# A change to a kernel

A Trainium2 kernel in raw Bass. Each change is traced through the code before it is run; then its result is given, and at the end why.

## The inputs

From the reference program:

~~~python
kernel_name = 'mk_dlrm_tower_d1_rec_r8_5defe3'
~~~

The reference program's inputs, by name, type and shape:

~~~text
r_bottom_output: float32 [512, 128]
ids: int32 [512, 26]
tbl_0: float32 [125000, 128]
tbl_1: float32 [12500, 128]
tbl_2: float32 [1000, 128]
tbl_3: float32 [12500, 128]
tbl_4: float32 [12500, 128]
tbl_5: float32 [1000, 128]
tbl_6: float32 [12500, 128]
tbl_7: float32 [12500, 128]
tbl_8: float32 [1250, 128]
tbl_9: float32 [1000, 128]
tbl_10: float32 [12500, 128]
tbl_11: float32 [1000, 128]
tbl_12: float32 [1250, 128]
tbl_13: float32 [1000, 128]
tbl_14: float32 [1250, 128]
tbl_15: float32 [12500, 128]
tbl_16: float32 [1250, 128]
tbl_17: float32 [12500, 128]
tbl_18: float32 [1000, 128]
tbl_19: float32 [1250, 128]
tbl_20: float32 [1000, 128]
tbl_21: float32 [1250, 128]
tbl_22: float32 [1000, 128]
tbl_23: float32 [1000, 128]
tbl_24: float32 [1250, 128]
tbl_25: float32 [1250, 128]
W_top1: float32 [479, 512]
b_top1: float32 [512]
W_top2: float32 [512, 256]
b_top2: float32 [256]
W_top3: float32 [256, 1]
~~~

## The kernel

This version passes the check below.

~~~python
from contextlib import ExitStack
import concourse.bass as bass
from concourse import mybir
FP32 = mybir.dt.float32
FP32R = mybir.dt.float32r
INT32 = mybir.dt.int32
ALU = mybir.AluOpType
ACT = mybir.ActivationFunctionType
def feature_slots(small, first_half, F):
    always = [f for f in range(1, F) if f not in small]
    return [0] + always + small[first_half:] + small[:first_half]
def triangle(F, CH):
    rows = [F - 1 - CH * m for m in range(F // CH)]
    return rows, [sum(rows[:m]) for m in range(len(rows))]
def dlrm_program(nc, bottom_t, ids, ids_t, tables, small, first_half, w1_pairs, w1_bottom, b1, W2, b2, W3, y_out):
    P = 128
    D, B = bottom_t.shape
    TABLES = len(tables)
    F = TABLES + 1
    TILES = B // P
    FS = 32
    GS = P // FS
    GROUPS = P // GS
    H1, H2 = W2.shape
    N1, N2 = H1 // P, H2 // P
    NR = 8
    Q = tables[small[0] - 1].shape[0] // NR
    assert all(tables[f - 1].shape[0] == NR * Q for f in small)
    PLAIN = 2
    HB = B // 2
    TH = TILES // 2
    lookups = [(0, j) for j in range(first_half)]
    lookups += [(1, j) for j in (*range(PLAIN, len(small)), *range(PLAIN))]
    LK = len(lookups)
    half_done = [first_half - 1, LK - 1]
    def splits(q):
        return q >= PLAIN and lookups[q][1] not in [j for _, j in lookups[PLAIN:q]]
    def splits_by(q):
        return sum(splits(i) for i in range(q + 1))
    loads = [q for q in range(LK) if q < PLAIN or splits(q)]
    WB = 3
    def split_no(j):
        return next(splits_by(q) for q in range(PLAIN, LK) if lookups[q][1] == j)
    def by_act(q):
        return 1 + q % 2 if splits(q) else 2
    def chunks_a(q):
        return sum(by_act(i) for i in range(q))
    def chunks_v(q):
        return NR * q - chunks_a(q)
    RA, RV = 6, 14
    RI = 5
    slots = feature_slots(small, first_half, F)
    slot_of = {f: s for s, f in enumerate(slots)}
    TU = 4
    def gathered(t):
        return slots[1:F - (first_half if t < TH else len(small))]
    def xunits(t):
        g = gathered(t)
        return [g[i:i + TU] for i in range(0, len(g), TU)]
    place = {f: k for k, f in enumerate(gathered(0))}
    GB = 4
    GU = 2 * GB
    NG = GROUPS // GU
    last = TILES - 1
    FR = 3
    CH = 3
    rows, first_row = triangle(F, CH)
    KZ = sum(rows)
    PACKS = len(rows)
    WEIGHTS = 6
    def xposes(t, u0=0, u1=F):
        return [("xpose", t, u) for u in range(u0, min(u1, len(xunits(t))))]
    def grams(t):
        return [("gram", NG * t + v) for v in range(NG)]
    def smalls(q0, q1):
        return [("small", q) for q in range(q0, q1)]
    def woven(steps, others, start=0):
        out = []
        others = list(others)
        for n, x in enumerate(steps[:-1]):
            out.append(x)
            if n >= start and others:
                out.append(others.pop(0))
        return out + others + steps[-1:]
    def named(text):
        kinds = {"s": "small", "g": "gram", "a": "layer 1", "b": "layer 2", "c": "layer 3"}
        return [("xpose", int(w[1]), int(w[2])) if w[0] == "x" else (kinds[w[0]], int(w[1:])) for w in text.split()]
    plan = named("""s0 s1 s2 x00 s3 x01 s4 x02 s5 x03 s6 x04
g0 g1 x10 g2 g3 x11 s7 s8 x12 s9 s10 x13 a0 s11 x14 b0 g4 x20 c0 s12 g5 s13 g6 x21 g7 s14 x22 x23 x24
g8 g9 x30 g10 g11 a1 x31 b1 x32 c1 x33 x34 g12 g13 g14 g15 a2 b2 c2 a3 b3 c3""")
    xsteps = [x for x in plan if x[0] in ("small", "xpose")]
    def copier(x):
        return "dve" if x[0] == "xpose" and x[1] and x[2] % 2 else "act"
    def copies_by(engine, x):
        return sum(copier(y) == engine for y in xsteps[:xsteps.index(x) + 1])
    def fills(x):
        return sum(y[0] != "small" for y in xsteps[:xsteps.index(x) + 1])
    ctx = ExitStack()
    with ctx:
        def sb(name, shape, dt=FP32):
            return ctx.enter_context(nc.sbuf_tensor(name, shape, dt))
        def pb(name, shape):
            return ctx.enter_context(nc.psum_tensor(name, shape, FP32))
        def sem(name):
            return ctx.enter_context(nc.semaphore(name))
        idx = sb("idx", [P, TILES, TABLES], INT32)
        ident = sb("ident", [P, P])
        row_int = sb("row_int", [P, NR], INT32)
        row = sb("row", [P, NR])
        minus_row = sb("minus_row", [P, NR])
        feat = sb("feat", [P, 2, len(gathered(0)), D])
        whole = sb("whole", [Q, WB, NR, D])
        hi = sb("hi", [Q, len(small), NR, D], FP32R)
        lo = sb("lo", [Q, len(small), NR, D], FP32R)
        ids_all = sb("ids_all", [Q, RI, HB], INT32)
        distance = sb("distance", [Q, HB])
        onehot_a = sb("onehot_a", [Q, RA, HB], FP32R)
        onehot_v = sb("onehot_v", [Q, RV, HB], FP32R)
        featT = sb("featT", [D, FR * P, FS])
        bottomT = sb("bottomT", [D, B])
        z = sb("z", [F, F, P])
        zT = sb("zT", [P, 2, CH, P])
        w1z = sb("w1z", [KZ, CH, H1])
        w1b = sb("w1b", [D, H1])
        w2 = sb("w2", [P, N1, H2])
        w3 = sb("w3", [P, N2])
        b1c = sb("b1c", [P, N1])
        b2c = sb("b2c", [P, N2])
        h1 = sb("h1", [P, N1, P])
        h2 = sb("h2", [P, N2, P])
        y = sb("y", [1, B])
        psX = [pb(f"psX{i}", [P, TU, P]) for i in range(2)]
        psG = [pb(f"psG{i}", [P, 2, 512]) for i in range(2)]
        psL = [pb(f"psL{i}", [P, 4, P]) for i in range(2)]
        idx_in = sem("idx_in")
        bottom_in = sem("bottom_in")
        rows_in = [[sem(f"rows_in_{t}_{u}") for u in range(len(xunits(t)))] for t in range(TILES)]
        whole_in = [sem(f"whole_in_{i}") for i in range(WB)]
        ids_in = [sem(f"ids_in_{i}") for i in range(RI)]
        weights_in = sem("weights_in")
        ident_zeroed = sem("ident_zeroed")
        ident_made = sem("ident_made")
        row_numbered = sem("row_numbered")
        row_made = sem("row_made")
        pads_zeroed = sem("pads_zeroed")
        hi_made = sem("hi_made")
        lo_made = sem("lo_made")
        distance_made = sem("distance_made")
        onehot_a_made = sem("onehot_a_made")
        onehot_v_made = sem("onehot_v_made")
        onehot_a_used = sem("onehot_a_used")
        onehot_v_used = sem("onehot_v_used")
        xfilled = sem("xfilled")
        xcopied_a = sem("xcopied_a")
        xcopied_v = sem("xcopied_v")
        gram_done = sem("gram_done")
        zcopied_a = sem("zcopied_a")
        zcopied_v = sem("zcopied_v")
        packed = [sem(f"packed_{i}") for i in range(2)]
        packed_by_pool = sem("packed_by_pool")
        l1_done = sem("l1_done")
        h1_a = sem("h1_a")
        h1_v = sem("h1_v")
        l2_done = sem("l2_done")
        h2_a = sem("h2_a")
        h2_v = sem("h2_v")
        l3_done = sem("l3_done")
        y_made = sem("y_made")
        y_out_done = sem("y_out_done")
        xcopied = {"act": xcopied_a, "dve": xcopied_v}
        block = ctx.enter_context(nc.Block())
        def gram_block(n, s):
            v = psG[n % 2][FS * s:FS * s + F, :, 0:GB * GS * F]
            return v.rearrange("i k (g s j) -> i s j k g", g=GB, s=GS)[:, s]
        def z_block(n, s):
            b0 = GS * GU * (n % NG)
            v = z[:, :, b0:b0 + GS * GU].rearrange("i j (k g s) -> i s j k g", k=2, s=GS)
            return v[:, s]
        def tileT(t):
            b0 = P * ((t + 1) % FR)
            return featT[:, b0:b0 + P, :]
        def pack(eng, t, m, done):
            eng.dma_start(zT[first_row[m]:first_row[m] + rows[m], t % 2, :, :],
                          z[CH * m + 1:F, CH * m:CH * m + CH, :]).then_inc(done, 16)
        POOL_PACKS = 3
        @block.sync
        def _(sp):
            def load_ids(q):
                h, j = lookups[q]
                if q >= RI:
                    sp.wait_ge(onehot_a_made, chunks_a(q - RI + 1))
                    sp.wait_ge(onehot_v_made, chunks_v(q - RI + 1))
                sp.dma_start(ids_all[:, q % RI], ids_t[small[j] - 1:small[j], HB * h:HB * (h + 1)].to_broadcast([Q, HB])
                             ).then_inc(ids_in[q % RI], 16)
            def load_small(q):
                l = loads.index(q)
                if l >= WB:
                    before = loads[l - WB]
                    if before < PLAIN:
                        sp.wait_ge(onehot_a_used, chunks_a(before + 1))
                        sp.wait_ge(onehot_v_used, chunks_v(before + 1))
                    else:
                        sp.wait_ge(lo_made, splits_by(before))
                sp.dma_start(whole[:, l % WB], tables[small[lookups[q][1]] - 1].rearrange("(q r) d -> q r d", r=NR)
                             ).then_inc(whole_in[l % WB], 16)
            sp.dma_start(idx[:], ids.rearrange("(t p) f -> p t f", p=P)).then_inc(idx_in, 16)
            for j in range(2):
                load_ids(j)
                load_small(j)
            load_small(2)
            for q in range(2, RI):
                load_ids(q)
            sp.dma_start(bottomT[:], bottom_t).then_inc(bottom_in, 16)
            WEIGHT_LOADS = [
                (w1z[:], w1_pairs.rearrange("(c p) n -> p c n", c=CH)),
                (w1b[:], w1_bottom),
                (w2[:], W2.rearrange("(k p) n -> p k n", p=P)),
                (w3[:], W3.rearrange("(k p) o -> p (k o)", p=P)),
                (b1c[:], b1.rearrange("(k p) -> p k", p=P)),
                (b2c[:], b2.rearrange("(k p) -> p k", p=P)),
            ]
            WEIGHTS_AFTER = first_half - 3
            def pack_tile(t):
                sp.wait_ge(zcopied_a, 2 * NG * (t + 1))
                sp.wait_ge(zcopied_v, 2 * NG * (t + 1))
                if t >= 2:
                    sp.wait_ge(l1_done, N1 * (t - 1))
                for m in range(POOL_PACKS if t == last else 0, PACKS):
                    pack(sp, t, m, packed[t % 2])
            for kind, *at in plan:
                if kind == "small":
                    q = at[0]
                    if q + WB in loads:
                        load_small(q + WB)
                    if q + RI < LK:
                        load_ids(q + RI)
                    if q == WEIGHTS_AFTER:
                        with nc.allow_non_contiguous_dma(reason="a bias or a weight column over partitions"):
                            for dst, src in WEIGHT_LOADS:
                                sp.dma_start(dst, src).then_inc(weights_in, 16)
                elif kind == "gram" and at[0] % NG == NG - 1:
                    pack_tile(at[0] // NG)
            sp.wait_ge(y_made, TILES)
            sp.dma_start(y_out.rearrange("b o -> o b"), y[0:1, :]).then_inc(y_out_done, 16)
            sp.wait_ge(y_out_done, 16)
        @block.gpsimd
        def _(pool):
            nc.gpsimd.memset(ident[:], 0.0).then_inc(ident_zeroed, 1)
            nc.gpsimd.iota(row_int[:], pattern=[[1, NR]], base=0, channel_multiplier=NR).then_inc(row_numbered, 1)
            pool.wait_ge(ident_zeroed, 1)
            nc.gpsimd.affine_select(out=ident[:], in_=ident[:], compare_op=ALU.not_equal, fill=1.0, base=0,
                                    pattern=[[-1, P]], channel_multiplier=1).then_inc(ident_made, 1)
            pool.wait_ge(idx_in, 16)
            for t in range(TILES):
                for u, unit in enumerate(xunits(t)):
                    if t >= 2:
                        pool.wait_ge(xfilled, fills(("xpose", t - 2, u)))
                    for f in unit:
                        nc.gpsimd.indirect_dma_start(
                            feat[:, t % 2, place[f], :], None, tables[f - 1],
                            bass.IndirectOffsetOnAxis(idx[:, t, f - 1:f], 0)).then_inc(rows_in[t][u], 16)
            pool.wait_ge(zcopied_a, 2 * NG * TILES)
            pool.wait_ge(zcopied_v, 2 * NG * TILES)
            pool.wait_ge(l1_done, N1 * (last - 1))
            for m in range(POOL_PACKS):
                pack(pool, last, m, packed_by_pool)
        @block.tensor
        def _(pe):
            def x_free(n):
                if n >= 2:
                    before = xsteps[n - 2]
                    pe.wait_ge(xcopied[copier(before)], copies_by(copier(before), before))
            def look_up(n, q):
                x_free(n)
                h, j = lookups[q]
                out = psX[n % 2][:, 0:TH, :].rearrange("d t b -> d (t b)")
                if q < PLAIN:
                    pe.wait_ge(whole_in[q % WB], 16)
                else:
                    pe.wait_ge(hi_made, split_no(j))
                    pe.wait_ge(lo_made, split_no(j))
                ca = by_act(q)
                for r in range(NR):
                    if r < ca:
                        k = chunks_a(q) + r
                        onehot, made, used = onehot_a[:, k % RA, :], onehot_a_made, onehot_a_used
                    else:
                        k = chunks_v(q) + r - ca
                        onehot, made, used = onehot_v[:, k % RV, :], onehot_v_made, onehot_v_used
                    pe.wait_ge(made, k + 1)
                    if q < PLAIN:
                        done = nc.tensor.matmul(out, whole[:, q % WB, r, :], onehot.bitcast(FP32),
                                                start=(r == 0), stop=(r == NR - 1))
                    else:
                        nc.tensor.matmul(out, hi[:, j, r, :], onehot, start=(r == 0), stop=False)
                        done = nc.tensor.matmul(out, lo[:, j, r, :], onehot, start=False, stop=(r == NR - 1))
                    done.then_inc(used, 1)
            def transpose(n, t, u):
                x_free(n)
                pe.wait_ge(rows_in[t][u], 16 * len(xunits(t)[u]))
                for k, f in enumerate(xunits(t)[u]):
                    done = nc.tensor.transpose(psX[n % 2][:, k, :], feat[:, t % 2, place[f], :], ident[:])
                done.then_inc(xfilled, 1)
            def gram(n):
                t, v = n // NG, n % NG
                if v == 0:
                    newest = ("xpose", t, len(xunits(t)) - 1)
                    pe.wait_ge(xcopied_a, max(copies_by("act", newest),
                                              copies_by("act", ("small", half_done[t // TH]))))
                    if copies_by("dve", newest):
                        pe.wait_ge(xcopied_v, copies_by("dve", newest))
                if n == 0:
                    pe.wait_ge(pads_zeroed, 1)
                if n >= 2:
                    pe.wait_ge(zcopied_a, 2 * (n - 1))
                    pe.wait_ge(zcopied_v, 2 * (n - 1))
                for g in range(GU):
                    b = GS * (GU * v + g)
                    four = tileT(t)[:, b:b + GS, :]
                    done = nc.tensor.matmul(psG[n % 2][:, g // GB, (g % GB) * GS * F:(g % GB + 1) * GS * F],
                                            four.rearrange("d s f -> d (s f)"), four[:, :, 0:F],
                                            start=True, stop=True)
                done.then_inc(gram_done, 1)
            def layer_1(t):
                if t == 0:
                    pe.wait_ge(weights_in, 16 * WEIGHTS)
                if t >= 1:
                    pe.wait_ge(h2_v, t)
                    pe.wait_ge(y_made, t)
                mine = POOL_PACKS if t == last else 0
                pe.wait_ge(packed[t % 2], 16 * (PACKS * (t // 2 + 1) - mine))
                if mine:
                    pe.wait_ge(packed_by_pool, 16 * mine)
                h1_read = (h1_a, h1_v)
                for o in range(N1):
                    if o >= 2:
                        pe.wait_ge(h1_read[o % 2], 2 * t + o // 2)
                    out = psL[o % 2][:, o // 2, :]
                    for c in range(CH):
                        nc.tensor.matmul(out, w1z[:, c, P * o:P * (o + 1)], zT[0:KZ, t % 2, c, :],
                                         start=(c == 0), stop=False)
                    nc.tensor.matmul(out, w1b[:, P * o:P * (o + 1)], bottomT[:, P * t:P * (t + 1)],
                                     start=False, stop=True).then_inc(l1_done, 1)
            def layer_2(t):
                pe.wait_ge(h1_a, 2 * (t + 1))
                for o in range(N2):
                    for c in range(N1):
                        if (o, c) == (0, N1 - 1):
                            pe.wait_ge(h1_v, 2 * (t + 1))
                        elif (o, c) == (0, 1):
                            pe.wait_ge(h1_v, 2 * t + 1)
                        done = nc.tensor.matmul(psL[o][:, 2, :], w2[:, c, P * o:P * (o + 1)],
                                                h1[:, c, :], start=(c == 0), stop=(c == N1 - 1))
                    done.then_inc(l2_done, 1)
            def layer_3(t):
                for c, ready in enumerate((h2_a, h2_v)):
                    pe.wait_ge(ready, t + 1)
                    done = nc.tensor.matmul(psL[0][0:1, 3, :], w3[:, c:c + 1], h2[:, c, :],
                                            start=(c == 0), stop=(c == N2 - 1))
                done.then_inc(l3_done, 1)
            pe.wait_ge(ident_made, 1)
            for kind, *at in plan:
                if kind == "small":
                    look_up(xsteps.index((kind, *at)), *at)
                elif kind == "xpose":
                    transpose(xsteps.index((kind, *at)), *at)
                elif kind == "gram":
                    gram(*at)
                elif kind == "layer 1":
                    layer_1(*at)
                elif kind == "layer 2":
                    layer_2(*at)
                else:
                    layer_3(*at)
        def copy_rows(eng_copy, t, u):
            k, s0 = len(xunits(t)[u]), slot_of[xunits(t)[u][0]]
            n = xsteps.index(("xpose", t, u))
            return eng_copy(tileT(t)[:, :, s0:s0 + k],
                            psX[n % 2][:, 0:k, :].rearrange("d f b -> d b f"))
        @block.scalar
        def _(act):
            def split_high(q):
                l, j = loads.index(q), lookups[q][1]
                act.wait_ge(whole_in[l % WB], 16 * (l // WB + 1))
                nc.scalar.activation(hi[:, j], whole[:, l % WB], ACT.Copy).then_inc(hi_made, 1)
            def make_onehot(q):
                act.wait_ge(ids_in[q % RI], 16 * (q // RI + 1))
                for r in range(by_act(q)):
                    k = chunks_a(q) + r
                    if k:
                        act.wait_ge(onehot_a_made, k)
                    nc.scalar.activation(distance[:], ids_all[:, q % RI], ACT.Abs,
                                         bias=minus_row[0:Q, r:r + 1]).then_inc(distance_made, 1)
                    act.wait_ge(distance_made, k + 1)
                    if k >= RA:
                        act.wait_ge(onehot_a_used, k - RA + 1)
                    nc.scalar.activation(onehot_a[:, k % RA, :], distance[:], ACT.Relu, bias=1.0,
                                         scale=-1.0).then_inc(onehot_a_made, 1)
            def copy_looked_up(q):
                h, j = lookups[q]
                n = xsteps.index(("small", q))
                act.wait_ge(onehot_v_used, chunks_v(q + 1))
                t = TH * h
                if q == first_half:
                    act.wait_ge(gram_done, NG * (t + TH - FR))
                b0 = P * ((t + 1) % FR)
                nc.scalar.activation(featT[:, b0:b0 + HB, slot_of[small[j]]],
                                     psX[n % 2][:, 0:TH, :].rearrange("d t b -> d (t b)"),
                                     ACT.Copy).then_inc(xcopied_a, 1)
            def copy_transposed(t, u):
                n = xsteps.index(("xpose", t, u))
                act.wait_ge(xfilled, fills(("xpose", t, u)))
                if u == 0:
                    act.wait_ge(bottom_in, 16)
                    nc.scalar.activation(tileT(t)[:, :, slot_of[0]], bottomT[:, P * t:P * (t + 1)], ACT.Copy)
                copy_rows(lambda out, in_: nc.scalar.activation(out, in_, ACT.Copy), t, u).then_inc(xcopied_a, 1)
            def copy_gram(n):
                t = n // NG
                if t and n % NG == 0:
                    act.wait_ge(packed[(t - 1) % 2], 16 * PACKS * ((t + 1) // 2))
                act.wait_ge(gram_done, n + 1)
                for s in (0, 1):
                    nc.scalar.activation(z_block(n, s), gram_block(n, s), ACT.Copy).then_inc(zcopied_a, 1)
            def layer_1(t):
                if t == 0:
                    act.wait_ge(weights_in, 16 * WEIGHTS)
                for o in (0, 2):
                    act.wait_ge(l1_done, N1 * t + o + 1)
                    nc.scalar.activation(h1[:, o, :], psL[0][:, o // 2, :], ACT.Relu,
                                         bias=b1c[:, o:o + 1]).then_inc(h1_a, 1)
            def layer_2(t):
                act.wait_ge(l2_done, N2 * t + 1)
                nc.scalar.activation(h2[:, 0, :], psL[0][:, 2, :], ACT.Relu, bias=b2c[:, 0:1]).then_inc(h2_a, 1)
            def layer_3(t):
                act.wait_ge(l3_done, t + 1)
                nc.scalar.activation(y[0:1, P * t:P * (t + 1)], psL[0][0:1, 3, :], ACT.Copy).then_inc(y_made, 1)
            act.wait_ge(row_made, 2)
            make_onehot(0)
            make_onehot(1)
            for kind, *at in plan:
                if kind == "small":
                    q, = at
                    if q + 2 < LK and splits(q + 2):
                        split_high(q + 2)
                    if q + 2 < LK:
                        make_onehot(q + 2)
                    copy_looked_up(q)
                elif kind == "xpose":
                    if copier((kind, *at)) == "act":
                        copy_transposed(*at)
                elif kind == "gram":
                    copy_gram(*at)
                elif kind == "layer 1":
                    layer_1(*at)
                elif kind == "layer 2":
                    layer_2(*at)
                else:
                    layer_3(*at)
        @block.vector
        def _(dve):
            def split_low(q):
                j = lookups[q][1]
                dve.wait_ge(hi_made, splits_by(q))
                nc.vector.tensor_tensor(lo[:, j], whole[:, loads.index(q) % WB], hi[:, j], ALU.subtract
                                        ).then_inc(lo_made, 1)
            def prepare(q):
                if splits(q):
                    split_low(q)
                dve.wait_ge(ids_in[q % RI], 16 * (q // RI + 1))
                for r in range(by_act(q), NR):
                    k = chunks_v(q) + r - by_act(q)
                    if k >= RV:
                        dve.wait_ge(onehot_v_used, k - RV + 1)
                    nc.vector.tensor_scalar(onehot_v[:, k % RV, :], ids_all[:, q % RI], row[0:Q, r:r + 1],
                                            None, ALU.is_equal).then_inc(onehot_v_made, 1)
            def copy_transposed(t, u):
                dve.wait_ge(xfilled, fills(("xpose", t, u)))
                copy_rows(nc.vector.tensor_copy, t, u).then_inc(xcopied_v, 1)
            def copy_gram(n):
                t = n // NG
                if t and n % NG == 0:
                    dve.wait_ge(packed[(t - 1) % 2], 16 * PACKS * ((t + 1) // 2))
                dve.wait_ge(gram_done, n + 1)
                for s in (2, 3):
                    nc.vector.tensor_copy(z_block(n, s), gram_block(n, s)).then_inc(zcopied_v, 1)
            def layer_1(t):
                if t == 0:
                    dve.wait_ge(weights_in, 16 * WEIGHTS)
                for o in (1, 3):
                    dve.wait_ge(l1_done, N1 * t + o + 1)
                    nc.vector.tensor_scalar(h1[:, o, :], psL[1][:, o // 2, :], b1c[:, o:o + 1], 0.0,
                                            ALU.add, ALU.max).then_inc(h1_v, 1)
            def layer_2(t):
                dve.wait_ge(l2_done, N2 * t + 2)
                nc.vector.tensor_scalar(h2[:, 1, :], psL[1][:, 2, :], b2c[:, 1:2], 0.0,
                                        ALU.add, ALU.max).then_inc(h2_v, 1)
            dve.wait_ge(row_numbered, 1)
            nc.vector.tensor_copy(row[:], row_int[:]).then_inc(row_made, 1)
            dve.wait_ge(row_made, 1)
            nc.vector.tensor_scalar(minus_row[:], row[:], -1.0, None, ALU.mult).then_inc(row_made, 1)
            nc.vector.memset(featT[:, :, F:FS], 0.0).then_inc(pads_zeroed, 1)
            prepare(0)
            for kind, *at in plan:
                if kind == "small":
                    if at[0] + 1 < LK:
                        prepare(at[0] + 1)
                elif kind == "xpose":
                    if copier((kind, *at)) == "dve":
                        copy_transposed(*at)
                elif kind == "gram":
                    copy_gram(*at)
                elif kind == "layer 1":
                    layer_1(*at)
                elif kind == "layer 2":
                    layer_2(*at)
def kernel(**inputs):
    import numpy as _np
    import concourse.bacc as _bacc
    from concourse import mybir as _mybir
    from concourse.bass_utils import run_bass_kernel_spmd as _run
    nc = _bacc.Bacc("TRN2", target_bir_lowering=False, num_devices=1)
    F = 1 + inputs["ids"].shape[1]
    table_names = [f"tbl_{i}" for i in range(F - 1)]
    small = [f for f in range(1, F) if inputs[table_names[f - 1]].shape[0] == 1000][:8]
    first_half = 7
    W1 = _np.asarray(inputs["W_top1"])
    slots, CH = feature_slots(small, first_half, F), 3
    rows, first_row = triangle(F, CH)
    w1_pairs = _np.zeros((CH, sum(rows), W1.shape[1]), W1.dtype)
    for i in range(F):
        for j in range(i + 1, F):
            f, g = sorted((slots[i], slots[j]))
            pair = f * (F - 1) - f * (f - 1) // 2 + g - f - 1
            w1_pairs[i % CH, first_row[i // CH] + j - (CH * (i // CH) + 1)] = W1[pair]
    laid_out = {
        "bottom_t": _np.asarray(inputs["r_bottom_output"]).T,
        "ids": inputs["ids"],
        "ids_t": _np.asarray(inputs["ids"]).T,
        "w1_pairs": w1_pairs.reshape(-1, W1.shape[1]),
        "w1_bottom": W1[F * (F - 1) // 2:],
        "b1": inputs["b_top1"], "W2": inputs["W_top2"], "b2": inputs["b_top2"], "W3": inputs["W_top3"],
        **{name: inputs[name] for name in table_names},
    }
    arrays, args = {}, {}
    for name, value in laid_out.items():
        a = _np.ascontiguousarray(value)
        arrays[f"in_{name}"] = a
        args[name] = nc.dram_tensor(f"in_{name}", a.shape, _mybir.dt.from_np(a.dtype), kind="ExternalInput").ap()
    y = nc.dram_tensor("out_y", (inputs["ids"].shape[0], 1), _mybir.dt.float32, kind="ExternalOutput").ap()
    dlrm_program(nc, args["bottom_t"], args["ids"], args["ids_t"], [args[n] for n in table_names], small, first_half,
                 args["w1_pairs"], args["w1_bottom"], args["b1"], args["W2"], args["b2"], args["W3"], y)
    r = _run(nc, [arrays], core_ids=[0])
    return r.results[0]["out_y"]
~~~

## The check

Each version is built for the chip and then run in the instruction-level simulator with its race detector on. The run must end, and the outputs must be finite and agree with the reference within bounds. A version can fail by a data race, a semaphore race, a deadlock, NaN or inf, wrong values, a read of memory that it has not written, or a refusal by the build. The simulator fills memory that was never written with NaN and refuses most reads of bytes that still belong to an earlier tile.

## Change 1, to the kernel above

~~~diff
--- before.py
+++ after.py
@@ -26,7 +26,7 @@
     NR = 8
     Q = tables[small[0] - 1].shape[0] // NR
     assert all(tables[f - 1].shape[0] == NR * Q for f in small)
-    PLAIN = 2
+    PLAIN = 1
     HB = B // 2
     TH = TILES // 2
     lookups = [(0, j) for j in range(first_half)]
@@ -38,7 +38,7 @@
     def splits_by(q):
         return sum(splits(i) for i in range(q + 1))
     loads = [q for q in range(LK) if q < PLAIN or splits(q)]
-    WB = 3
+    WB = 4
     def split_no(j):
         return next(splits_by(q) for q in range(PLAIN, LK) if lookups[q][1] == j)
     def by_act(q):
@@ -47,8 +47,8 @@
         return sum(by_act(i) for i in range(q))
     def chunks_v(q):
         return NR * q - chunks_a(q)
-    RA, RV = 6, 14
-    RI = 5
+    RA, RV = 6, 12
+    RI = 4
     slots = feature_slots(small, first_half, F)
     slot_of = {f: s for s, f in enumerate(slots)}
     TU = 4
@@ -142,6 +142,7 @@
         ident_made = sem("ident_made")
         row_numbered = sem("row_numbered")
         row_made = sem("row_made")
+        minus_row_made = sem("minus_row_made")
         pads_zeroed = sem("pads_zeroed")
         hi_made = sem("hi_made")
         lo_made = sem("lo_made")
@@ -204,12 +205,9 @@
                 sp.dma_start(whole[:, l % WB], tables[small[lookups[q][1]] - 1].rearrange("(q r) d -> q r d", r=NR)
                              ).then_inc(whole_in[l % WB], 16)
             sp.dma_start(idx[:], ids.rearrange("(t p) f -> p t f", p=P)).then_inc(idx_in, 16)
-            for j in range(2):
-                load_ids(j)
-                load_small(j)
-            load_small(2)
-            for q in range(2, RI):
+            for q in range(WB):
                 load_ids(q)
+                load_small(q)
             sp.dma_start(bottomT[:], bottom_t).then_inc(bottom_in, 16)
             WEIGHT_LOADS = [
                 (w1z[:], w1_pairs.rearrange("(c p) n -> p c n", c=CH)),
@@ -434,7 +432,9 @@
             def layer_3(t):
                 act.wait_ge(l3_done, t + 1)
                 nc.scalar.activation(y[0:1, P * t:P * (t + 1)], psL[0][0:1, 3, :], ACT.Copy).then_inc(y_made, 1)
-            act.wait_ge(row_made, 2)
+            act.wait_ge(row_numbered, 1)
+            nc.scalar.activation(minus_row[:], row_int[:], ACT.Copy, scale=-1.0).then_inc(minus_row_made, 1)
+            act.wait_ge(minus_row_made, 1)
             make_onehot(0)
             make_onehot(1)
             for kind, *at in plan:
@@ -497,7 +497,6 @@
             dve.wait_ge(row_numbered, 1)
             nc.vector.tensor_copy(row[:], row_int[:]).then_inc(row_made, 1)
             dve.wait_ge(row_made, 1)
-            nc.vector.tensor_scalar(minus_row[:], row[:], -1.0, None, ALU.mult).then_inc(row_made, 1)
             nc.vector.memset(featT[:, :, F:FS], 0.0).then_inc(pads_zeroed, 1)
             prepare(0)
             for kind, *at in plan:
~~~

### Trace

1. The diff, hunk by hunk.
- `PLAIN = 2` becomes 1: `lookups`, `splits`, `loads`, `by_act`, chunk counts.
- `WB = 3` becomes 4: slots of `whole`, semaphores `whole_in`.
- `RA, RV = 6, 14` becomes 6, 12, and `RI = 5` becomes 4: `onehot_v`, `ids_all`, `ids_in`.
- A new semaphore `minus_row_made`.
- The SP prologue becomes one loop over `range(WB)` that loads ids and a table.
- ScalarE makes `minus_row` from `row_int`, instead of waiting for `row_made` at 2.
- VectorE loses its `minus_row` instruction.

2. Derived tables. The plan gives TILES = 4, so B = 512 and HB = 256; LK = 15. With PLAIN = 1 the lookups are (0,0)..(0,6), then (1,1)..(1,7), then (1,0). `splits(q)` holds for q = 1..6, for q = 13 (j = 7) and for q = 14 (j = 0, since `lookups[1:14]` holds no j = 0). That is eight splits. `loads` = [0,1,2,3,4,5,6,13,14]. `by_act` is 2,2,1,2,1,2,1 for q = 0..6, then 2 for q = 7..13, and 1 for q = 14.

3. Does `whole` with four slots get overwritten too early? The prologue loads l = 0..3. At small 0, `load_small(4)` takes slot 0 after `onehot_a_used` ≥ 2 and `onehot_v_used` ≥ 6, so lookup 0 is finished. At small 1, q = 5 takes slot 1 after `lo_made` ≥ 1; at small 2, q = 6 takes slot 2 after `lo_made` ≥ 2. At small 9, q = 13 is l = 7, slot 3, after `lo_made` ≥ 3; at small 10, q = 14 is l = 8, slot 0, after `lo_made` ≥ 4, the count of q = 4. Each count names the right VectorE subtraction, whose own wait is on ScalarE's `hi_made`. The slot arithmetic holds, provided each split really takes place.

4. Is each ids row loaded once, and before its reader? The prologue covers q = 0..3, equal to RI = 4; small 0..10 load q = 4..14. `load_ids(4)` waits for `chunks_a(1)` = 2 and `chunks_v(1)` = 6 made chunks, so both readers of slot 0 are finished. `ids_in[q % RI]` is awaited at 16, 32, 48 and 64 with the same formula, and one load per slot is in flight. This closes.

5. Does `RV = 12` block? Lookups 0 and 1 need 6 + 6 = 12 VectorE chunks, which fit. `prepare(2)` needs chunks 12..18 and waits for `onehot_v_used` ≥ 1 up to 7. Those uses come from lookups 0 and 1, whose chunks are already written. No cycle arises from the ring.

6. Is `minus_row` safe? `act.wait_ge(row_numbered, 1)` orders the Pool iota before the read; ScalarE takes an int32 SBUF input, scales by -1 and writes fp32. `act.wait_ge(minus_row_made, 1)` precedes `make_onehot(0)`, whose bias reads it. VectorE makes only `row`, and waits for `row_made` ≥ 1 before `prepare(0)`. ScalarE no longer needs `row_made`, and both readers leave `row_int` unwritten. This closes.

7. Space, since transposes and lookups fill 128 partitions of `psX`, D = 128; H1 = 512, H2 = 256. Bytes per partition: idx 416, ident 512, three rows 96, feat 19456, whole 16384, hi and lo 65536, ids 4096, distance 1024, onehots 6144 + 12288, featT 49152, bottomT 2048, z 13824, zT 3072, w1z 6144, w1b 2048, w2 4096, w3 and biases 32, h1 2048, h2 1024, y 2048. The sum is 211488 against about 212992 (208 KiB, as the Trainium skill's SBUF page gives it). It fits.

8. Who writes `hi[:, 1]`? With PLAIN = 1, q = 1 now splits and j = 1 has a slot in `hi`. The only writer of `hi` is `split_high(q)`, and its only call is `if q + 2 < LK and splits(q + 2): split_high(q + 2)` inside the plan loop, with q from 0. The arguments are therefore 2, 3, 4, 5, 6, 13 and 14. Before the loop stand only `make_onehot(0)` and `make_onehot(1)`. So `split_high(1)` is never issued, and no other line writes `hi[:, 1]`.

9. What does the VectorE side do about it? After `prepare(0)`, small 0 calls `prepare(1)`, and `splits(1)` is true, so `split_low(1)` is issued. It waits `hi_made` ≥ `splits_by(1)` = 1. ScalarE's `split_high(2)` at small 0 raises `hi_made` to 1, needing only `whole_in[2]` ≥ 16, which the prologue's third load supplies. So the wait passes, with the increment of another split. The subtraction then reads `whole[:, 1]`, which `split_low` itself never waits for, and `hi[:, 1]`, which holds nothing written.

10. Is the missing `whole_in[1]` wait a possible race too? Nothing before `split_low(1)` waits for `whole_in[1]`: `split_high(2)` waits for `whole_in[2]`, and the Trainium skill's DMA page says completion is not FIFO per issuing engine. So the read of `whole[:, 1]` has no wait on the semaphore of its own load. PE lookup 1 waits `hi_made` ≥ 1 and `lo_made` ≥ 1 and would use the same empty `hi[:, 1]`.

11. Does a hang come first? Seven increments of `hi_made` exist, while `split_low(14)` waits for `splits_by(14)` = 8, so that wait can never be met. It stands after small 13, long after `split_low(1)`.

12. Weighing. The read of `hi[:, 1]` by VectorE is certain on every schedule and comes near the start. `whole[:, 1]`, without a wait for `whole_in[1]`, is read by the same instruction; the hang at lookup 14 is certain but late. NaN would follow from the same unwritten bytes. The forecast is a read of memory never written, with a data race and NaN as nearest alternatives.

Verdict before the run: it reads memory that it has not written, or goes out of bounds (chance of passing: 2 in 100).

### Result

The version read memory that it had not written, or went out of bounds.

~~~text
RuntimeError: Attempt to read data for sbuf tensor hi (id: 13) accessed memory that's uninitialized
~~~

## Trying a fix

Step 8 found this: the tensor `hi` in the message is read at `hi[:, 1]` by `split_low(1)`, and `split_high(1)` is never issued. It must precede `split_high(2)`, so that `hi_made` at 1 counts it; this also supplies the missing `whole_in[1]` wait of step 10.

~~~diff
--- before.py
+++ after.py
@@ -437,4 +437,5 @@
             act.wait_ge(minus_row_made, 1)
             make_onehot(0)
+            split_high(1)
             make_onehot(1)
             for kind, *at in plan:
~~~

The first increment of `hi_made` now follows `whole_in[1]` and the write of `hi[:, 1]`, and later counts match `splits_by`, reaching 8 for `split_low(14)`. The prologue loads table 1 without a wait, so no cycle is added, and no space is. What remains are faults the early stop hid: the scaled `ACT.Copy` from int32, or the shorter rings with `RV = 12` and `RI = 4`. Their counts close on recount, so a pass is likely. Chance of passing: 88 in 100.

The patched version passed the check.

The pass confirms the missing producer and that `hi_made` reaches the later counts; it tests `ACT.Copy` with `scale=-1.0`, `RV = 12` and `RI = 4` only together and only in the simulator, and the version was not run on a chip. The patch cures the fault and keeps the change. `make_onehot(1)` now stands behind the wait for `whole_in[1]`. The literal 1 fits only `PLAIN = 1`: with `PLAIN = 0`, split 0 would need the same call.

## Why change 1 failed

The deciding rule, that a wait counts increments and not which split made them, comes from the code. In the original kernel `PLAIN = 2` made 2 the first split, so the `q + 2` lookahead reached every split and increment n of `hi_made` belonged to split n.

A chip would be harmed too, by stale bytes and then by a hang, which follows from the code and was not run: `split_low(6)` needs `hi_made` ≥ 6, only five increments exist by then, and the sixth, `split_high(13)`, sits behind a ScalarE wait for lookup 6.

The trace in hindsight. Step 8 decided it; step 9 shows how the wait passes anyway.

Step 12 is false in "the hang at lookup 14 is certain but late": on a run that gets past the unwritten read, the hang comes at lookup 6. After small 4 `hi_made` is 5 (splits 2 to 6), `split_low(6)` waits for 6, and ScalarE stops in `copy_looked_up(6)` before it can issue `split_high(13)`. Step 11 counts seven increments correctly but looks only at `split_low(14)`.

As step 10 says, the read of `whole[:, 1]` has no wait on the semaphore of its own load. The patched version has that wait and the missing increment: `split_high(1)` waits for `whole_in[1]`, VectorE follows through `hi_made`, and eight increments meet eight splits.

The patched version's pass shows, for the simulator, that the new `minus_row` and the SBUF space hold in that version.

To carry over. When a constant that starts a software pipeline is lowered, list the arguments with which each producer is actually called, prologue included, against those its consumers need. A counting semaphore can let a consumer pass on another item's increment.
